# Attention inner score tiles: the band mask moves from TensorE matmuls to a fused VectorE add-and-max, one semaphore step per tile

A Trainium2 kernel in raw Bass, reviewed for correctness before it was run.

## The reference

~~~python
import numpy as np
import jax
import jax.numpy as jnp
def _softmax(x, axis=-1):
    return jax.nn.softmax(x, axis=axis)
def _gelu(x):
    return jax.nn.gelu(x, approximate=True)
def _silu(x):
    return jax.nn.silu(x)
def _sigmoid(x):
    return jax.nn.sigmoid(x)
def _layernorm(x, axis=-1, eps=1e-05):
    m = jnp.mean(x, axis=axis, keepdims=True)
    v = jnp.var(x, axis=axis, keepdims=True)
    return (x - m) / jnp.sqrt(v + eps)
def _scatter_add(tgt, idx, src, axis=0):
    return tgt.at[idx].add(src)
def _segment_sum(src, seg, n):
    return jax.ops.segment_sum(src, seg, n)
kernel_name = 'mk_seq_preln_d1_jaxref_r8_f7b0b5'
def setup_inputs(seed: int=0):
    np.random.seed(seed)
    _w = jnp.asarray
    def _L0_attn_setup():
        import jax, jax.numpy as jnp
        import numpy as np
        import math
        DIM, NHEAD, WINDOW = (128, 16, 128)
        DK = DIM // NHEAD
        key = jax.random.key(seed)
        k1, k2, k3 = jax.random.split(key, 3)
        x = jax.random.normal(k1, (4, 256, DIM), dtype=jnp.float32)
        w_qkv = jax.random.normal(k2, (3 * DIM, DIM), dtype=jnp.float32) * (1.0 / math.sqrt(DIM))
        w_proj = jax.random.normal(k3, (DIM, DIM), dtype=jnp.float32) * (1.0 / math.sqrt(DIM))
        return {'x': x, 'w_qkv': w_qkv, 'w_proj': w_proj}
    _L0_attn_in = _L0_attn_setup()
    def _L0_ffn_setup():
        import jax, jax.numpy as jnp
        import numpy as np
        TOPK = 8
        BN_EPS = 1e-05
        key = jax.random.key(seed)
        ks = jax.random.split(key, 5)
        b, n, d = (2, 128, 128)
        h, nk, kd = (8, 32, 128)
        ne = nk * nk
        scale = 0.02
        return {'inputs': jax.random.normal(ks[0], (b, n, d), jnp.float32), 'gamma': jnp.ones((d,), jnp.float32), 'beta': jnp.zeros((d,), jnp.float32), 'w_q': jax.random.normal(ks[1], (2 * h * kd, d), jnp.float32) * scale, 'keys': jax.random.normal(ks[2], (h, nk, 2, kd), jnp.float32) * scale, 'key_in': jax.random.normal(ks[3], (ne, d), jnp.float32) * scale, 'key_out': jax.random.normal(ks[4], (ne, d), jnp.float32) * scale}
    _L0_ffn_in = _L0_ffn_setup()
    _d = {'L0_attn_x': _L0_attn_in['x'], 'L0_attn_w_qkv': _L0_attn_in['w_qkv'], 'L0_attn_w_proj': _L0_attn_in['w_proj'], 'L0_ffn_gamma': _L0_ffn_in['gamma'], 'L0_ffn_beta': _L0_ffn_in['beta'], 'L0_ffn_w_q': _L0_ffn_in['w_q'], 'L0_ffn_keys': _L0_ffn_in['keys'], 'L0_ffn_key_in': _L0_ffn_in['key_in'], 'L0_ffn_key_out': _L0_ffn_in['key_out']}
    _x0 = _d['L0_attn_x']
    _d['L0_attn_x'] = jax.random.normal(jax.random.fold_in(jax.random.key(seed), 1), (16, 512, 128), dtype=_x0.dtype)
    del _x0
    return _d
def reference(L0_attn_x, L0_attn_w_qkv, L0_attn_w_proj, L0_ffn_gamma, L0_ffn_beta, L0_ffn_w_q, L0_ffn_keys, L0_ffn_key_in, L0_ffn_key_out):
    def _L0_attn_ref(x, w_qkv, w_proj):
        import jax, jax.numpy as jnp
        import numpy as np
        import math
        DIM, NHEAD, WINDOW = (128, 16, 128)
        DK = DIM // NHEAD
        B, T, C = x.shape
        qkv = jnp.einsum('btc,oc->bto', x, w_qkv)
        q, k, v = jnp.split(qkv, 3, axis=-1)
        def heads(t):
            return t.reshape(B, T, NHEAD, DK).transpose(0, 2, 1, 3)
        q, k, v = (heads(q), heads(k), heads(v))
        attn = jnp.einsum('bhqd,bhkd->bhqk', q, k) / math.sqrt(DK)
        idx = jnp.arange(T)
        mask = jnp.abs(idx[None, :] - idx[:, None]) > WINDOW
        attn = jnp.where(mask[None, None], -1000000000.0, attn)
        p = jax.nn.softmax(attn, axis=-1)
        out = jnp.einsum('bhqk,bhkd->bhqd', p, v)
        out = out.transpose(0, 2, 1, 3).reshape(B, T, C)
        return jnp.einsum('btc,oc->bto', out, w_proj)
    def _L0_ffn_ref(inputs, gamma, beta, w_q, keys, key_in, key_out):
        import jax, jax.numpy as jnp
        import numpy as np
        TOPK = 8
        BN_EPS = 1e-05
        b, n, d = inputs.shape
        h, nk, _, kd = keys.shape
        k = TOPK
        x = inputs.reshape(b * n, d)
        mu = jnp.mean(x, axis=0)
        var = jnp.mean(jnp.square(x - mu), axis=0)
        xn = (x - mu) * jax.lax.rsqrt(var + BN_EPS) * gamma + beta
        q = (xn @ w_q.T).reshape(b, n, 2, h, kd).transpose(2, 0, 1, 3, 4)
        sim = jnp.einsum('pbnhd,hkpd->pbnhk', q, keys)
        s, i = jax.lax.top_k(sim, k)
        sx, sy = (s[0], s[1])
        ix, iy = (i[0], i[1])
        all_scores = (sx[..., :, None] + sy[..., None, :]).reshape(b, n, h, k * k)
        all_idx = (ix[..., :, None] * nk + iy[..., None, :]).reshape(b, n, h, k * k)
        scores, pk = jax.lax.top_k(all_scores, k)
        idx = jnp.take_along_axis(all_idx, pk, axis=-1)
        w_down = key_in[idx]
        w_up = key_out[idx]
        o = jnp.einsum('bnd,bnhkd->bnhk', inputs, w_down)
        o = jax.nn.gelu(o, approximate=False) * jax.nn.softmax(scores, axis=-1)
        return jnp.einsum('bnhk,bnhkd->bnd', o, w_up)
    x = L0_attn_x
    x = x + _L0_attn_ref(_layernorm(x, axis=-1), L0_attn_w_qkv, L0_attn_w_proj)
    x = x + _L0_ffn_ref(_layernorm(x, axis=-1), L0_ffn_gamma, L0_ffn_beta, L0_ffn_w_q, L0_ffn_keys, L0_ffn_key_in, L0_ffn_key_out)
    return x
_drawn_inputs = setup_inputs
def setup_inputs(seed=0):
    import zlib
    import numpy as np
    out = dict(_drawn_inputs(seed))
    spreads = {'L0_ffn_gamma': (1.0, 0.6), 'L0_ffn_beta': (0.0, 0.8)}
    factors = {'L0_ffn_w_q': 8.0, 'L0_ffn_keys': 8.0, 'L0_ffn_key_in': 8.0, 'L0_ffn_key_out': 8.0}
    for name, (base, spread) in spreads.items():
        noise = np.random.default_rng([zlib.crc32(name.encode()), seed]).standard_normal(out[name].shape)
        drawn = base * np.exp(spread * noise) if base else spread * noise
        out[name] = jnp.asarray(drawn.astype(out[name].dtype))
    for name, factor in factors.items():
        out[name] = (out[name] * factor).astype(out[name].dtype)
    return out
~~~

## The kernel before

This version passed the check below.

Parts that the change does not touch are left out, as marked.

~~~python
from contextlib import ExitStack
import numpy as np
import concourse.bass as bass
from concourse import mybir
F32 = mybir.dt.float32
BF16 = mybir.dt.bfloat16
ACT = mybir.ActivationFunctionType
ALU = mybir.AluOpType
AX = mybir.AxisListType
P = 128
SEQS = 16
T = 512
TILES = T // P
H = 16
DK = P // H
EPS = 1e-5
TERMS = 9
KQ = TERMS * DK
SHIFT = 3
HT = H // 2 * TILES
TWO_ONES = float(np.array([0x3F803F80], np.uint32).view(np.float32)[0])
SLOT_V = 32
SLOT_PT = 1280
VSLOT = ((6, 1), (10, 1), (14, 1), (2, 2))
ASLOT = (3, 8)
VSUB = TILES * H // 2 * SLOT_V
def attention(nc, ctx, x, w_qkvT, w_projT, identb, band, w_q, keysT, idf, bnst, KM, extra, x1_out, x2T_out, first):
    def sb(name, shape, dt=F32):
        return ctx.enter_context(nc.sbuf_tensor(name, shape, dt))
    def ps(name, shape, dt=F32):
        return ctx.enter_context(nc.psum_tensor(name, shape, dt))
    def sem(name):
        return ctx.enter_context(nc.semaphore(name))
    xs = x.rearrange("(s i p) c -> s p i c", i=TILES, p=P)
    x1s = x1_out.rearrange("(s i p) c -> s p i c", i=TILES, p=P)
    x2Ts = x2T_out.rearrange("c (s n) -> s c n", n=T)
    q_parts = nc.dram_tensor("q_parts", (3, P, T), BF16, kind="Internal").ap()
    k_parts = nc.dram_tensor("k_parts", (3, P, T), BF16, kind="Internal").ap()
    m_parts = nc.dram_tensor("m_parts", (3, H, T), BF16, kind="Internal").ap()
    wq = sb("wq", [P, 3 * P])
    wp = sb("wp", [P, P])
    WQF = sb("WQF", [P, 2 * FH, P])
    KT = sb("KT", [P, 2 * FH * NK])
    idb = sb("idb", [P, P], BF16)
    bandb = sb("bandb", [P, 2 * P], BF16)
    xin = [sb(f"xin{b}", [P, TILES, P]) for b in range(2)]
    xres = sb("xres", [P, TILES, P])
    st6 = sb("st6", [P, TILES, 6])
    mv = sb("mv", [P, TILES, 2])
    ve = sb("ve", [P, TILES])
    half = sb("half", [P, TILES])
    rs = sb("rs", [P, TILES])
    xn = sb("xn", [P, TILES, P])
    xnT = [sb(f"xnT{b}", [P, T]) for b in range(2)]
    qp = sb("qp", [P, 3, T], BF16)
    kp = sb("kp", [P, 3, T], BF16)
    rq = sb("rq", [P, T])
    rk = sb("rk", [P, T])
    Q = [sb(f"Q{b}", [P, H, T], BF16) for b in range(2)]
    K = [sb(f"K{b}", [P, H, T], BF16) for b in range(2)]
    V = [sb(f"V{b}", [P, 2 * VSUB + SLOT_V]) for b in range(2)]
    mx = sb("mx", [P, H, TILES])
    mp = sb("mp", [HT, 3, P], BF16)
    rm = sb("rm", [HT, P])
    PT = sb("PT", [P, 8, SLOT_PT])
    U = [sb(f"U{b}", [P, 2, T]) for b in range(2)]
    rec = sb("rec", [P, 2, 2 * H])
    A = sb("A", [P, TILES, P])
    AT = sb("AT", [P, T])
# ... lines 70 to 76 left out
    SX = ps("SX", [P, 2, 256])
    SY = ps("SY", [P, 2, 512])
    TX = ps("TX", [P, 2, 256])
    TY = ps("TY", [P, 2, 512])
    PV = ps("PV", [P, T])
    MB = ps("MB", [P, TILES, P])
    names = ("waits_passed max_parts_stored memory_loaded keys_merged keys_copied consts_loaded "
             "v_pads_set k_ones_set x_variance x_rstd x_loaded xn_ready xn_turned xnT_ready q_product "
             "q_part1 q_rest q_part2 q_part3 k_product k_part1 k_rest k_part2 k_part3 v_product "
             "v_ready q_stored k_stored heads_0_7_loaded heads_8_15_loaded outer_scores inner_scores "
             "outer_maxima inner_maxima outer_scoresT inner_scoresT outer_exp inner_exp exp_masked "
             "values_product values_copied maxima_turned max_part1 max_rest max_part2 max_part3 "
             "max_rows_loaded att_turned att_normed attT_product attT_copied projected x1_ready "
             "x1_variance x1_rstd x2_ready x2_turned x2T_ready bn_stats_ready residual_loaded "
             "x1_stored x2T_stored x_stats x_means sums_inverted x1_stats x1_means first_loaded").split()
    S = {n: sem("a_" + n) for n in names}
# ... lines 93 to 95 left out
    SHARED = [(1, "mt1", -1, "max_rest", 2, 2), (3, "att0", -2, "att_normed", 2, 1), (4, "xnT", 1, "xnT_ready", 1, 1),
              (5, "q", 1, "q_rest", 1, 1), (7, "k", 1, "k_rest", 1, 1), (8, "att1", -2, "att_normed", 2, 2),
              (9, "mt0", 0, "max_rest", 2, 1), (11, "at", -2, "attT_copied", 1, 1),
              (12, "pj", -2, "x1_ready", 1, 1), (13, "v", 0, "v_ready", 1, 1), (15, "x2T", -2, "x2T_ready", 1, 1)]
    ORDER = [n for _, n, *_ in SHARED]
    def bank_free(pe, name, t, c):
        at = ORDER.index(name)
        for back in range(1, len(SHARED) + 1):
            j, dt = (at - back) % len(SHARED), -1 if back > at else 0
            _, _, off, sname, per, nth = SHARED[j]
            if 0 <= c + dt + off < SEQS:
                pe.wait_ge(S[sname], (t + dt + off) * per + nth)
                return
    def await_(eng, semaphore, count):
        eng.wait_ge(semaphore, count)
        eng.sem_inc(S["waits_passed"], 1)
    def v_slots(b):
        x = VSUB + SLOT_V // 2
        return V[b][:, 0:2 * x].rearrange("p (s x) -> p s x", s=2)[:, :, 0:VSUB].rearrange("p s (m w) -> p s m w", w=SLOT_V)
    block = ctx.enter_context(nc.Block())
    @block.sync
    def _(sp):
        sp.dma_start(xin[0][:, :, :], xs[0]).then_inc(S["x_loaded"], 16)
        for dst, src in ((wq[:, :], w_qkvT), (wp[:, :], w_projT), (idb[:, :], identb), (bandb[:, :], band)):
            sp.dma_start(dst, src).then_inc(S["consts_loaded"], 16)
        for dst, src in extra[:1]:
            sp.dma_start(dst, src).then_inc(S["consts_loaded"], 16)
        sp.wait_ge(S["x_loaded"], 16)
        sp.dma_start(xin[1][:, :, :], xs[1]).then_inc(S["x_loaded"], 16)
        sp.wait_ge(S["x_loaded"], 32)
        for dst, src in [(WQF[:, :, :], w_q.rearrange("(g k) d -> k g d", k=P)), (KT[:, :], keysT)] + extra[1:]:
            sp.dma_start(dst, src).then_inc(S["memory_loaded"], 16)
        def back(t, half_, b):
            hs = slice(8 * half_, 8 * half_ + 8)
            to = S["heads_0_7_loaded"] if half_ == 0 else S["heads_8_15_loaded"]
            for a in range(3):
# ... lines 132 to 137 left out
        def shift_rows(t, half_, b):
            hs = slice(8 * half_, 8 * half_ + 8)
            sp.dma_start(m_parts[:, hs, :].rearrange("r h (i n) -> (h i) r n", n=P), mp[:, :, :]).then_inc(S["max_parts_stored"], 16)
            await_(sp, S["max_parts_stored"], 16 * (2 * t + half_ + 1))
            sp.dma_start(Q[b][KQ:KQ + 3, hs, :], m_parts[:, hs, :]).then_inc(S["max_rows_loaded"], 16)
        def step(t, c):
            if 0 <= c - 2 < SEQS:
# ... lines 145 to 170 left out
            if 0 <= c - 2 < SEQS:
                if c == SEQS + 1:
                    x1_first, x2T_first = first
                    sp.wait_ge(S["x1_stored"], 16)
                    sp.dma_start(x1_first[:, :, :], x1s[0]).then_inc(S["first_loaded"], 16)
# ... lines 176 to 190 left out
    def _(pool):
# ... lines 192 to 197 left out
        def mask(out, pairs, stop_low):
            s = 1 if stop_low else -1
            return nc.gpsimd.affine_select(out=out, in_=out, compare_op=ALU.is_ge, fill=0.0, base=0,
                                           pattern=([[0, 2]] if pairs else []) + [[s, P]], channel_multiplier=-s)
        def step(t, c):
            for h in range(H):
# ... lines 204 to 206 left out
                if 0 <= c - 1 < SEQS:
                    pt = PT[:, h % 8, :]
                    y = pt[:, 512:1280].rearrange("p (j n) -> p j n", j=2)
                    await_(pool, S["outer_exp"], (t - 1) * H + h + 1)
                    mask(pt[:, 128:256], False, False).then_inc(S["exp_masked"], 1)
                    mask(pt[:, 256:384], False, True).then_inc(S["exp_masked"], 1)
                    await_(pool, S["inner_exp"], (t - 1) * H + h + 1)
                    mask(y[:, :, 0:128], True, True).then_inc(S["exp_masked"], 1)
                    mask(y[:, :, 256:384], True, False).then_inc(S["exp_masked"], 1)
                if h == 13 and 0 <= c - 2 < SEQS:
                    pool.wait_ge(S["x1_variance"], t - 1)
# ... lines 218 to 220 left out
    def _(act):
        act.wait_ge(S["v_pads_set"], 5)
        def step(t, c):
            b = c % 2
            for h in range(H):
# ... lines 226 to 229 left out
                if h == 4 and 0 <= c + 1 < SEQS:
# ... lines 231 to 233 left out
                    nc.scalar.copy(xnT[1 - b][:, :].rearrange("p (i n) -> p i n", n=P), MB[:, :, :]).then_inc(S["xnT_ready"], 1)
                for hh, nm, src, dst, r, sc in ((5, "q", MB, qp, rq, DK ** -0.5), (7, "k", MB, kp, rk, 1.0)):
                    if h == hh and 0 <= c + 1 < SEQS:
                        act.wait_ge(S[nm + "_product"], t + 2)
                        if c >= 0:
                            act.wait_ge(S[nm + "_stored"], 16 * (t + 1))
                        nc.scalar.mul(dst[:, 0, :].rearrange("p (i n) -> p i n", n=P), src[:, :, :], sc).then_inc(S[nm + "_part1"], 1)
                    if h == hh + 1 and 0 <= c + 1 < SEQS:
                        act.wait_ge(S[nm + "_rest"], t + 2)
                        nc.scalar.copy(dst[:, 1, :], r[:, :]).then_inc(S[nm + "_part2"], 1)
                if h == 8 and c == -1:
                    act.wait_ge(S["keys_merged"], 1)
                    nc.scalar.copy(KM[:, :], MB[:, :, :].rearrange("p i n -> p (i n)")).then_inc(S["keys_copied"], 1)
                if h == 13 and 0 <= c < SEQS:
                    act.wait_ge(S["v_product"], t + 1)
                    if c >= 2:
                        act.wait_ge(S["values_product"], (t - 1) * 4)
                    nc.scalar.copy(v_slots(b)[:, :, :, 0:DK], MB[:, :, :].rearrange("p (s i) (m d) -> p s (i m) d", s=2, d=DK)).then_inc(S["v_ready"], 1)
                for g, (sl, ds_) in enumerate(VSLOT):
                    if g % 2 and h == sl and 0 <= c - ds_ < SEQS:
                        act.wait_ge(S["values_product"], (t - ds_) * 4 + g + 1)
# ... lines 255 to 277 left out
        def shift(s, nth):
            act.wait_ge(S["maxima_turned"], s * 2 + nth)
            prev = (s * 2 + nth - 1)
            if not isinstance(prev, int) or prev >= 1:
                act.wait_ge(S["max_rows_loaded"], prev * 16)
            nc.scalar.mul(mp[:, 0, :], MB[0:HT, 0, :], -1.0).then_inc(S["max_part1"], 1)
# ... lines 284 to 287 left out
    def _(dve):
        def stats(part, s, src, a6, av, ae, s1, s2, to):
            if part == 0:
                for i in range(TILES):
                    nc.vector.bn_stats(a6[:, i, :], src[:, i, :]).then_inc(s1, 1)
                return
            await_(dve, s1, (s + 1) * TILES)
            for i in range(TILES):
                nc.vector.bn_aggr(av[:, i, :], a6[:, i, :]).then_inc(s2, 1)
            dve.wait_ge(s2, (s + 1) * TILES)
            nc.vector.tensor_scalar(ae[:, :], av[:, :, 1], EPS, None, ALU.add).then_inc(to, 1)
        def norm(src, av, r, dst, to):
            for i in range(TILES):
                o = nc.vector.tensor_scalar(dst[:, i, :], src[:, i, :], av[:, i, 0:1], r[:, i:i + 1], ALU.subtract, ALU.mult)
            o.then_inc(to, 1)
        def shift(s, nth):
            dve.wait_ge(S["max_part1"], s * 2 + nth)
            nc.vector.scalar_tensor_tensor(out=rm[:, :], in0=MB[0:HT, 0, :], scalar=-1.0, in1=mp[:, 0, :],
                                           op0=ALU.mult, op1=ALU.subtract).then_inc(S["max_rest"], 1)
            dve.wait_ge(S["max_part2"], s * 2 + nth)
            nc.vector.tensor_tensor(mp[:, 2, :], rm[:, :], mp[:, 1, :], ALU.subtract).then_inc(S["max_part3"], 1)
        def step(t, c):
            b = c % 2
            for h in range(H):
                if 0 <= c < SEQS:
                    n = t * H + h + 1
                    dve.wait_ge(S["outer_scores"], n)
                    if h == 0 and c >= 1:
                        dve.wait_ge(S["maxima_turned"], t * 2 - 1)
                    if h == 8 and c >= 1:
                        dve.wait_ge(S["maxima_turned"], t * 2)
                    nc.vector.tensor_reduce(mx[:, h, 0:4:3], SX[:, :, :], AX.X, ALU.max).then_inc(S["outer_maxima"], 1)
                    dve.wait_ge(S["inner_scores"], n)
                    nc.vector.tensor_reduce(mx[:, h, 1:3], SY[:, :, 0:384], AX.X, ALU.max).then_inc(S["inner_maxima"], 1)
                if h == 1 and 0 <= c - 1 < SEQS:
                    shift(t - 1, 2)
                if h == 9 and 0 <= c < SEQS:
                    shift(t, 1)
                if h == 0 and 0 <= c + 1 < SEQS:
                    dve.wait_ge(S["x_loaded"], 16 * (t + 2))
                    stats(0, t + 1, xin[1 - b], st6, mv, ve, S["x_stats"], S["x_means"], S["x_variance"])
                if h == 1 and 0 <= c + 1 < SEQS:
                    stats(1, t + 1, xin[1 - b], st6, mv, ve, S["x_stats"], S["x_means"], S["x_variance"])
                if h == 3 and 0 <= c + 1 < SEQS:
                    dve.wait_ge(S["x_rstd"], t + 2)
                    if c >= 0:
                        dve.wait_ge(S["xn_turned"], t + 1)
                    norm(xin[1 - b], mv, rs, xn, S["xn_ready"])
                if c == -1 and h in (4, 7):
                    both = K[0 if h == 4 else 1][64:P, :, :].rearrange("p h n -> p (h n)").bitcast(F32)
                    nc.vector.memset(both, TWO_ONES).then_inc(S["k_ones_set"], 1)
                for hh, nm, dst, r, sc in ((5, "q", qp, rq, DK ** -0.5), (7, "k", kp, rk, 1.0)):
                    if h == hh and 0 <= c + 1 < SEQS:
                        dve.wait_ge(S[nm + "_part1"], t + 2)
                        nc.vector.scalar_tensor_tensor(out=r[:, :].rearrange("p (i n) -> p i n", n=P), in0=MB[:, :, :], scalar=sc,
                                                       in1=dst[:, 0, :].rearrange("p (i n) -> p i n", n=P),
                                                       op0=ALU.mult, op1=ALU.subtract).then_inc(S[nm + "_rest"], 1)
                    if h == hh + 1 and 0 <= c + 1 < SEQS:
                        dve.wait_ge(S[nm + "_part2"], t + 2)
                        nc.vector.tensor_tensor(dst[:, 2, :], r[:, :], dst[:, 1, :], ALU.subtract).then_inc(S[nm + "_part3"], 1)
                for i, sl in enumerate(ASLOT):
                    if h == sl and 0 <= c - 2 < SEQS:
                        n = (t - 2) * 2 + i + 1
# ... lines 351 to 356 left out
                if h == 12 and 0 <= c - 2 < SEQS:
                    dve.wait_ge(S["projected"], t - 1)
                    dve.wait_ge(S["residual_loaded"], 16 * (t - 1))
                    if c - 2 >= 1:
                        dve.wait_ge(S["x1_stored"], 16 * (t - 2))
                    nc.vector.tensor_tensor(X1[:, :, :], MB[:, :, :], xres[:, :, :], ALU.add).then_inc(S["x1_ready"], 1)
                if h == 13 and 0 <= c - 2 < SEQS:
                    dve.wait_ge(S["x1_ready"], t - 1)
                    stats(0, t - 2, X1, t6, tv, te, S["x1_stats"], S["x1_means"], S["x1_variance"])
                    stats(1, t - 2, X1, t6, tv, te, S["x1_stats"], S["x1_means"], S["x1_variance"])
                if h == 14 and 0 <= c - 2 < SEQS:
                    dve.wait_ge(S["x1_rstd"], t - 1)
                    norm(X1, tv, trs, X2, S["x2_ready"])
            if 0 <= c - 2 < SEQS:
                dve.wait_ge(S["x2T_ready"], t - 1)
                nc.vector.bn_stats(bnst[:, t - 2, :] if isinstance(t, int) else bnst[:, bass.ds(t - 2, 1), :].rearrange("p o n -> p (o n)"), X2T[:, :]).then_inc(S["bn_stats_ready"], 1)
        steps(dve, step)
    @block.tensor
    def _(pe):
        pe.wait_ge(S["consts_loaded"], 80)
        pe.wait_ge(S["v_pads_set"], 5)
        HI, LO = bandb[:, 0:P], bandb[:, P:2 * P]
        def scores(t, c, h):
            b, n = c % 2, t * H + h + 1
            if h == 0:
                pe.wait_ge(S["heads_0_7_loaded"], 192 * (t + 1))
            if h == 8:
                pe.wait_ge(S["heads_8_15_loaded"], 192 * (t + 1))
            def tile(out, i, k0, k1, clear=True):
                pe.matmul(out, Q[b][0:KQ, h, i * P:(i + 1) * P], K[b][0:KQ, h, k0 * P:k1 * P],
                          start=clear, stop=False, skip_group_check=True)
            def outside(out, band_):
                return pe.matmul(out, idb[:, :], band_, start=False, stop=True, skip_group_check=True)
            if c > 0 or h > 0:
                pe.wait_ge(S["outer_maxima"], n - 1)
            tile(SX[:, 0, :], 0, 0, 2)
            tile(SX[:, 1, :], 3, 2, 4, False)
            outside(SX[:, :, :].rearrange("p j n -> p (j n)")[:, P:3 * P], bandb[:, :]).then_inc(S["outer_scores"], 1)
            if c > 0 or h > 0:
                pe.wait_ge(S["inner_maxima"], n - 1)
            for n, i in enumerate((1, 2)):
                tile(SY[:, n, 0:3 * P], i, i - 1, i + 2)
                outside(SY[:, n, 0:P], LO)
                o = outside(SY[:, n, 2 * P:3 * P], HI)
            o.then_inc(S["inner_scores"], 1)
        def scoresT(t, c, h):
            s = t - 1
            b, n = (c - 1) % 2, s * H + h + 1
            R = KQ + SHIFT
            if h == 0:
                pe.wait_ge(S["max_rows_loaded"], 32 * s + 16)
            if h == 8:
                pe.wait_ge(S["max_rows_loaded"], 32 * s + 32)
            def tile(out, j, q0, q1):
                return pe.matmul(out[:, 0:(q1 - q0) * P], K[b][0:R, h, j * P:(j + 1) * P], Q[b][0:R, h, q0 * P:q1 * P],
                                 start=True, stop=True, skip_group_check=True)
            if c > 1 or h > 0:
                pe.wait_ge(S["outer_exp"], n - 1)
            tile(TX[:, 0, :], 0, 0, 2)
            tile(TX[:, 1, :], 3, 2, 4).then_inc(S["outer_scoresT"], 1)
            if c > 1 or h > 0:
                pe.wait_ge(S["inner_exp"], n - 1)
            tile(TY[:, 0, :], 1, 0, 3)
            tile(TY[:, 1, :], 2, 1, 4).then_inc(S["inner_scoresT"], 1)
        SPAN = [(0, 0, 2), (512, 0, 3), (896, 1, 4), (256, 2, 4)]
        def values(s, c, g):
            b = c % 2
            pe.wait_ge(S["exp_masked"], (s * H + 4 * g + 4) * 4)
            if g == 0:
                pe.wait_ge(S["v_ready"], s + 1)
            if g % 2 == 0 and (c > 0 or g > 0):
                pe.wait_ge(S["values_copied"], s * 2 + g // 2)
            for j, (at, q0, q1) in enumerate(SPAN):
                for e in range(4):
                    h, slot = 4 * g + e, g % 2 * VSUB + (j * 8 + g // 2 * 4 + e) * SLOT_V
                    o = pe.matmul(PV[32 * e:32 * e + 32, q0 * P:q1 * P], V[b][:, slot:slot + SLOT_V],
                                  PT[:, h % 8, at:at + (q1 - q0) * P], start=(j == 0 and g % 2 == 0), stop=(j == 3 and g % 2 == 1),
                                  skip_group_check=True)
            o.then_inc(S["values_product"], 1)
        def step(t, c):
            b = c % 2
            for h in range(H):
                if 0 <= c < SEQS:
                    scores(t, c, h)
                if h == 1 and 0 <= c - 1 < SEQS:
                    bank_free(pe, "mt1", t, c)
                    pe.wait_ge(S["inner_maxima"], t * H)
                    pe.transpose(MB[0:HT, 0, :], mx[:, 8:16, :].rearrange("p h i -> p (h i)"), idf[:, :]).then_inc(S["maxima_turned"], 1)
                if h == 9 and 0 <= c < SEQS:
                    bank_free(pe, "mt0", t, c)
                    pe.wait_ge(S["inner_maxima"], t * H + 8)
                    pe.transpose(MB[0:HT, 0, :], mx[:, 0:8, :].rearrange("p h i -> p (h i)"), idf[:, :]).then_inc(S["maxima_turned"], 1)
                if h == 4 and 0 <= c + 1 < SEQS:
                    bank_free(pe, "xnT", t, c)
                    pe.wait_ge(S["xn_ready"], t + 2)
                    for i in range(TILES):
                        o = pe.transpose(MB[:, i, :], xn[:, i, :], idf[:, :])
                    o.then_inc(S["xn_turned"], 1)
                if h == 5 and 0 <= c + 1 < SEQS:
                    bank_free(pe, "q", t, c)
                    pe.wait_ge(S["xnT_ready"], t + 2)
                    pe.matmul(MB[:, :, :], wq[:, 0:P], xnT[1 - b][:, :], start=True, stop=True).then_inc(S["q_product"], 1)
                if h == 7 and 0 <= c + 1 < SEQS:
                    bank_free(pe, "k", t, c)
                    pe.matmul(MB[:, :, :], wq[:, P:2 * P], xnT[1 - b][:, :], start=True, stop=True).then_inc(S["k_product"], 1)
                if h == 8 and c == -1:
                    pe.wait_ge(S["memory_loaded"], 16 * (2 + len(extra) - 1))
                    pe.wait_ge(S["k_rest"], 1)
                    mb = MB[:, :, :].rearrange("p i n -> p (i n)")
                    for g in range(2 * FH):
                        o = pe.matmul(mb[:, g * NK:(g + 1) * NK], WQF[:, g, :], KT[:, g * NK:(g + 1) * NK], start=True, stop=True)
                    o.then_inc(S["keys_merged"], 1)
                    pe.wait_ge(S["keys_copied"], 1)
                if h == 13 and 0 <= c < SEQS:
                    bank_free(pe, "v", t, c)
                    for i in range(TILES):
                        o = pe.matmul(MB[:, :, :].rearrange("p (s i) n -> p s (i n)", s=2)[:, :, i * P // 2:(i + 1) * P // 2],
                                      xnT[b][:, i * P:(i + 1) * P], wq[:, 2 * P:3 * P], start=True, stop=True)
                    o.then_inc(S["v_product"], 1)
                for i, sl in enumerate(ASLOT):
                    if h == sl and 0 <= c - 2 < SEQS:
                        bank_free(pe, f"att{i}", t, c)
                        pe.wait_ge(S["values_copied"], (t - 1) * 2)
                        for n in range(4):
                            k = 2 * i + n // 2
                            o = pe.transpose(MB[:, n, :], U[b][:, n % 2, k * P:(k + 1) * P], idf[:, :])
                        o.then_inc(S["att_turned"], 1)
                if h == 11 and 0 <= c - 2 < SEQS:
                    bank_free(pe, "at", t, c)
                    for i in range(TILES):
                        o = pe.transpose(MB[:, i, :], A[:, i, :], idf[:, :])
                    o.then_inc(S["attT_product"], 1)
                if h == 12 and 0 <= c - 2 < SEQS:
                    bank_free(pe, "pj", t, c)
                    for i in range(TILES):
                        o = pe.matmul(MB[:, i, :], AT[:, i * P:(i + 1) * P], wp[:, :], start=True, stop=True)
                    o.then_inc(S["projected"], 1)
                if h == 15 and 0 <= c - 2 < SEQS:
                    bank_free(pe, "x2T", t, c)
                    pe.wait_ge(S["x2_ready"], t - 1)
                    for i in range(TILES):
                        o = pe.transpose(MB[:, i, :], X2[:, i, :], idf[:, :])
                    o.then_inc(S["x2_turned"], 1)
                for g, (sl, ds_) in enumerate(VSLOT):
                    if h == sl and 0 <= c - ds_ < SEQS:
                        values(t - ds_, c - ds_, g)
# ... lines 503 to 505 left out
GROUPS = 16
GT = 4
GN = GT * P
FH = 8
NK = 32
NE = NK * NK
BLK = NE // P
TOPK = 8
CAND = 20
RING = 16
WRING = 8
EVEN_PARTS = ((), (), (), (), ((1, 0), (1, 1), (1, 2), (1, 3), (1, 4), (1, 5), (2, 0), (2, 1)), (), ((1, 6),), ((1, 7),))
ODD_PARTS = ((), (), ((1, 2),), ((1, 3),), ((1, 4), (1, 5)), (), ((1, 6),), ((1, 7),))
SIM0 = 2
SLOT_A, SLOT_OUT, SLOT_SIM, SLOT_B = 0, 2, 4, 6
COPY_B, COPY_A, COPY_OUT, COPY_SIM = 1, 3, 5, 7
def ffn(nc, ctx, x1, x2T, KM, key_in, key_out, gb, ident, bnst, first, out):
    def sb(name, shape, dt=F32):
        return ctx.enter_context(nc.sbuf_tensor(name, shape, dt))
    def ps(name, shape, dt=F32):
        return ctx.enter_context(nc.psum_tensor(name, shape, dt))
    def sem(name):
        return ctx.enter_context(nc.semaphore(name))
# ... lines 529 to 538 left out
    BNT = [sb(f"BNT{b}", [P, GN]) for b in range(2)]
    GE = [sb(f"GE{b}", [P, BLK, GN]) for b in range(2)]
    OUT = [sb(f"OUT{b}", [P, GT, P]) for b in range(2)]
    SIM = [sb(f"SIM{b}", [P, 2, FH, NK]) for b in range(4)]
    M8Y = [sb(f"M8Y{b}", [P, FH, TOPK]) for b in range(2)]
    CD = sb("CD", [P, FH, CAND])
    D8 = sb("D8", [P, FH, TOPK])
    E8 = sb("E8", [P, FH, TOPK])
    Z = sb("Z", [P, FH])
    LZ = sb("LZ", [P, FH])
    NB = [sb(f"NB{b}", [P, FH]) for b in range(2)]
    SUM = [sb(f"SUM{b}", [P, NE]) for b in range(RING)]
    W = [sb(f"W{b}", [P, NE]) for b in range(WRING)]
    CT = [sb(f"CT{b}", [P, BLK, P]) for b in range(2)]
    E = [ps(f"E{b}", [P, NE]) for b in range(2)]
    WT = ps("WT", [P, BLK, P])
    MB = ps("MB2", [P, GN])
    SMALL = ps("SMALL", [P, 4, FH, TOPK])
    M8X = [SMALL[:, b, :, :] for b in range(2)]
    TOP = [SMALL[:, 2 + b, :, :] for b in range(2)]
# ... lines 559 to 562 left out
    S = {n: sem("f_" + n) for n in names}
# ... lines 564 to 692 left out
    def _(dve):
        nc.vector.bn_aggr(mvb[:, :], bnst[:, :, :].rearrange("p s n -> p (s n)")).then_inc(S["bn_mean"], 1)
        dve.wait_ge(S["bn_mean"], 1)
        nc.vector.tensor_scalar(vb[:, :], mvb[:, 1:2], EPS, None, ALU.add).then_inc(S["bn_variance"], 1)
        dve.wait_ge(S["bn_rstd"], 1)
        nc.vector.tensor_tensor(ab[:, 0:1], rb[:, :], gb[:, 0:1], ALU.mult).then_inc(S["bn_coef"], 1)
        dve.wait_ge(S["bn_coef"], 1)
        nc.vector.tensor_tensor(mvb[:, 1:2], mvb[:, 0:1], ab[:, 0:1], ALU.mult).then_inc(S["bn_coef"], 1)
        dve.wait_ge(S["bn_coef"], 2)
        nc.vector.tensor_tensor(ab[:, 1:2], gb[:, 1:2], mvb[:, 1:2], ALU.subtract).then_inc(S["bn_coef"], 1)
        dve.wait_ge(S["bn_coef"], 3)
        def choose(part, j, r, q):
# ... lines 705 to 712 left out
            if part == 4:
# ... lines 714 to 717 left out
                nc.vector.tensor_tensor(CD[:, :, 12:16].rearrange("p h (a b) -> p h a b", a=2),
                                        x[:, :, 2:4].unsqueeze(3).broadcast_to([P, FH, 2, 2]),
                                        y[:, :, 0:2].unsqueeze(2).broadcast_to([P, FH, 2, 2]), ALU.add)
                nc.vector.tensor_tensor(CD[:, :, 16:20], x[:, :, 4:8], y[:, :, 0:1].broadcast_to([P, FH, 4]), ALU.add).then_inc(S["candidates"], 1)
            if part == 5:
                await_(dve, S["candidates"], j + 1)
# ... lines 724 to 728 left out
            if part == 6:
                dve.wait_ge(S["top_exp"], j + 1)
                nc.vector.tensor_reduce(Z[:, :], E8[:, :, :], AX.X, ALU.add).then_inc(S["exp_sum"], 1)
            if part == 7:
                dve.wait_ge(S["log_sum"], j + 1)
                nc.vector.scalar_tensor_tensor(out=NB[q][:, :], in0=LZ[:, :], scalar=-1.0, in1=TOP[q][:, :, 0], op0=ALU.mult, op1=ALU.subtract).then_inc(S["bias_ready"], 1)
        dve.wait_ge(S["x2T_loaded"], 16)
        nc.vector.tensor_scalar(BNT[0][:, :], X2T[0][:, :], ab[:, 0:1], ab[:, 1:2], ALU.mult, ALU.add).then_inc(S["bn_rows"], 1)
        for part in range(8):
            choose(part, 0, 0, 0)
# ... lines 739 to 743 left out
        def group(g, b, more):
            for k in range(GT):
# ... lines 746 to 749 left out
                for h in range(FH):
                    for ahead, part in (ODD_PARTS if k % 2 else EVEN_PARTS)[h]:
                        if more or k < GT - ahead:
                            choose(part, j + ahead, (k + ahead) % 4, (k + ahead) % 2)
                    if h == 1 and real:
# ... lines 755 to 762 left out
    def _(pe):
        def similar(j, b, k):
            pe.matmul(MB[:, :], BNT[b][:, k * P:(k + 1) * P], KM[:, :], start=True, stop=True).then_inc(S["sim_product"], 1)
        def o_block(b, e):
            pe.matmul(MB[:, :], key_in[:, e * P:(e + 1) * P], X2T[b][:, :], start=True, stop=True).then_inc(S["expert_product"], 1)
        for e in range(BLK):
            if e == SIM0:
# ... lines 770 to 774 left out
            pe.matmul(E[e // 2 % 2][:, e % 2 * GN:(e % 2 + 1) * GN], key_in[:, e * P:(e + 1) * P], X2T[0][:, :],
                      start=True, stop=True).then_inc(S["expert_product"], 1)
        for k in (1, 2):
            pe.wait_ge(S["sim_copied"], k)
            similar(k, 0, k)
        def outputs(j, g, b, k):
            po = MB[:, 0:P]
            pe.wait_ge(S["x1_loaded"], (g + 1) * 16)
            pe.matmul(po, ident[:, :], X1[b][:, k, :], start=True, stop=False)
            pe.wait_ge(S["experts_weighted"], j + 1)
            for e in range(BLK):
                o = pe.matmul(po, CT[k % 2][:, e, :], key_out[:, e, :], start=False, stop=(e == BLK - 1))
            o.then_inc(S["out_product"], 1)
        def group(g, b, more):
            for k in range(GT):
                j = g * GT + k
                real = not (isinstance(j, int) and j == 0)
                for h in range(FH):
# ... lines 793 to 797 left out
                    if h == SLOT_OUT and real:
                        pe.wait_ge(S["sim_copied"], j + 3 if more or k < 2 else GROUPS * GT)
                        pe.wait_ge(S["expert_copied"], (g + 1) * BLK + (2 * k + 1 if more else 0))
                        wait_pos(pe, S["out_copied"], j - 1)
                        outputs(j - 1, *((g, b, k - 1) if k else (g - 1, 1 - b, GT - 1)))
                    if h == SLOT_SIM and (more or k < 1):
                        pe.wait_ge(S["bn_rows"], (g + 1) if k < 1 else (g + 2))
                        pe.wait_ge(S["expert_copied"], (g + 1) * BLK + (2 * k + 1 if more else 0))
# ... lines 806 to 808 left out
                        pe.wait_ge(S["sim_copied"], j + 4)
                        o_block(1 - b, 2 * k + 1)
                    pe.wait_ge(S["weights_masked"], j * FH + h + 1)
                    if h == 0:
                        wait_pos(pe, S["experts_weighted"], j)
                    for e in range(BLK):
                        o = pe.matmul(WT[:, e, :], W[h % WRING][:, e * P:(e + 1) * P], ident[:, :], is_transpose=True,
                                      start=(h == 0 and e % 4 == 0), stop=(h == FH - 1), skip_group_check=True)
                    o.then_inc(S["weights_turned"], 1)
        steps(pe, group)
        pe.wait_ge(S["out_copied"], GROUPS * GT - 1)
        outputs(GROUPS * GT - 1, GROUPS - 1, 1, GT - 1)
def program(nc, x, w_qkvT, w_projT, ident, identb, band, w_q, keysT, key_inT, key_out, gb, out):
    x1 = nc.dram_tensor("x1", (SEQS * T, P), F32, kind="Internal").ap()
    x2T = nc.dram_tensor("x2T", (P, SEQS * T), F32, kind="Internal").ap()
    with ExitStack() as both:
        def sb(name, shape):
            return both.enter_context(nc.sbuf_tensor(name, shape, F32))
        idf = sb("idf", [P, P])
        KI = sb("KI", [P, NE])
        KO = sb("KO", [P, BLK, P])
        KM = sb("KM", [P, 2 * FH * NK])
        GB = sb("GB", [P, 2])
        bnst = sb("bnst", [P, SEQS, 6])
        first = [sb("X1_first", [P, TILES, P]), sb("X2T_first", [P, T])]
        extra = [(idf[:, :], ident), (KI[:, :], key_inT), (KO[:, :, :], key_out), (GB[:, :], gb)]
        with ExitStack() as ctx:
            attention(nc, ctx, x, w_qkvT, w_projT, identb, band, w_q, keysT, idf, bnst, KM, extra, x1, x2T, first)
        with ExitStack() as ctx:
            ffn(nc, ctx, x1, x2T, KM, KI, KO, GB, idf, bnst, first, out)
def kernel(L0_attn_x, L0_attn_w_qkv, L0_attn_w_proj, L0_ffn_gamma, L0_ffn_beta, L0_ffn_w_q, L0_ffn_keys,
           L0_ffn_key_in, L0_ffn_key_out):
    import ml_dtypes
    import numpy as np
    import concourse.bacc as bacc
    from concourse.bass_utils import run_bass_kernel_spmd
    w = np.asarray(L0_attn_w_qkv).reshape(3, P, P)
    dh = [w[n].reshape(H, DK, P).transpose(1, 0, 2).reshape(P, P) for n in range(2)]
    by_sub = np.arange(P).reshape(2, 2, 4, DK).transpose(1, 0, 2, 3).reshape(P)
    by_tile = np.arange(P).reshape(2, 2, 4, DK).transpose(0, 2, 1, 3).reshape(P)
    keep = np.arange(P)[None, :] >= np.arange(P)[:, None]
    arrays = {
        "x": np.asarray(L0_attn_x).reshape(SEQS * T, P),
        "w_qkvT": np.concatenate([dh[0].T, dh[1].T, w[2].T[:, by_sub]], axis=1),
        "w_projT": np.asarray(L0_attn_w_proj).T[by_tile],
        "ident": np.eye(P, dtype=np.float32),
        "identb": np.eye(P, dtype=np.float32).astype(ml_dtypes.bfloat16),
        "band": np.concatenate([np.where(keep.T, 0, -1e30), np.where(keep, 0, -1e30)], axis=1).astype(ml_dtypes.bfloat16),
        "w_q": np.asarray(L0_ffn_w_q),
        "keysT": np.asarray(L0_ffn_keys).transpose(3, 2, 0, 1).reshape(P, 2 * FH * NK),
        "key_inT": np.asarray(L0_ffn_key_in).T,
        "key_out": np.asarray(L0_ffn_key_out).reshape(BLK, P, P).transpose(1, 0, 2),
        "gb": np.stack([np.asarray(L0_ffn_gamma), np.asarray(L0_ffn_beta)], axis=1),
    }
    arrays = {name: np.ascontiguousarray(a) for name, a in arrays.items()}
    nc = bacc.Bacc("TRN2", target_bir_lowering=False, num_devices=1)
    args = {name: nc.dram_tensor("in_" + name, a.shape, mybir.dt.from_np(a.dtype), kind="ExternalInput").ap()
            for name, a in arrays.items()}
    out = nc.dram_tensor("out_0", (SEQS * T, P), F32, kind="ExternalOutput").ap()
    program(nc, out=out, **args)
    ran = run_bass_kernel_spmd(nc, [{"in_" + name: a for name, a in arrays.items()}], core_ids=[0])
    return ran.results[0]["out_0"].reshape(SEQS, T, P)
~~~

## The change

The row maxima of the two inner query tiles need the sliding-window band masked out. The earlier version added that mask in PSUM with four extra bf16 identity matmuls per head. This version leaves the raw scores in `SY` and lets VectorE add an fp32 band and take the maximum in one `tensor_tensor_reduce` per tile. `inner_scores` and `inner_maxima` now step once per tile, so TensorE can refill one `SY` bank while VectorE still reads the other.

~~~diff
--- before.py
+++ after.py
@@ -23,9 +23,9 @@
 SLOT_PT = 1280
 VSLOT = ((6, 1), (10, 1), (14, 1), (2, 2))
 ASLOT = (3, 8)
 VSUB = TILES * H // 2 * SLOT_V
-def attention(nc, ctx, x, w_qkvT, w_projT, identb, band, w_q, keysT, idf, bnst, KM, extra, x1_out, x2T_out, first):
+def attention(nc, ctx, x, w_qkvT, w_projT, identb, band, bands, w_q, keysT, idf, bnst, KM, extra, x1_out, x2T_out, first):
     def sb(name, shape, dt=F32):
         return ctx.enter_context(nc.sbuf_tensor(name, shape, dt))
     def ps(name, shape, dt=F32):
         return ctx.enter_context(nc.psum_tensor(name, shape, dt))
@@ -42,8 +42,10 @@
     WQF = sb("WQF", [P, 2 * FH, P])
     KT = sb("KT", [P, 2 * FH * NK])
     idb = sb("idb", [P, P], BF16)
     bandb = sb("bandb", [P, 2 * P], BF16)
+    bandf = sb("bandf", [P, 3 * P])
+    masked = sb("masked", [P, 3 * P])
     xin = [sb(f"xin{b}", [P, TILES, P]) for b in range(2)]
     xres = sb("xres", [P, TILES, P])
     st6 = sb("st6", [P, TILES, 6])
     mv = sb("mv", [P, TILES, 2])
@@ -115,9 +117,9 @@
     block = ctx.enter_context(nc.Block())
     @block.sync
     def _(sp):
         sp.dma_start(xin[0][:, :, :], xs[0]).then_inc(S["x_loaded"], 16)
-        for dst, src in ((wq[:, :], w_qkvT), (wp[:, :], w_projT), (idb[:, :], identb), (bandb[:, :], band)):
+        for dst, src in ((wq[:, :], w_qkvT), (wp[:, :], w_projT), (idb[:, :], identb), (bandb[:, :], band), (bandf[:, :], bands)):
             sp.dma_start(dst, src).then_inc(S["consts_loaded"], 16)
         for dst, src in extra[:1]:
             sp.dma_start(dst, src).then_inc(S["consts_loaded"], 16)
         sp.wait_ge(S["x_loaded"], 16)
@@ -305,8 +307,12 @@
             nc.vector.scalar_tensor_tensor(out=rm[:, :], in0=MB[0:HT, 0, :], scalar=-1.0, in1=mp[:, 0, :],
                                            op0=ALU.mult, op1=ALU.subtract).then_inc(S["max_rest"], 1)
             dve.wait_ge(S["max_part2"], s * 2 + nth)
             nc.vector.tensor_tensor(mp[:, 2, :], rm[:, :], mp[:, 1, :], ALU.subtract).then_inc(S["max_part3"], 1)
+        def masked_max(scores, k0, k1, out):
+            return nc.vector.tensor_tensor_reduce(out=masked[:, 0:(k1 - k0) * P], in0=scores, in1=bandf[:, k0 * P:k1 * P], scale=1.0,
+                                                  scalar=-3e38, op0=ALU.add, op1=ALU.max, accum_out=out)
+        dve.wait_ge(S["consts_loaded"], 96)
         def step(t, c):
             b = c % 2
             for h in range(H):
                 if 0 <= c < SEQS:
@@ -316,10 +322,12 @@
                         dve.wait_ge(S["maxima_turned"], t * 2 - 1)
                     if h == 8 and c >= 1:
                         dve.wait_ge(S["maxima_turned"], t * 2)
                     nc.vector.tensor_reduce(mx[:, h, 0:4:3], SX[:, :, :], AX.X, ALU.max).then_inc(S["outer_maxima"], 1)
-                    dve.wait_ge(S["inner_scores"], n)
-                    nc.vector.tensor_reduce(mx[:, h, 1:3], SY[:, :, 0:384], AX.X, ALU.max).then_inc(S["inner_maxima"], 1)
+                    dve.wait_ge(S["inner_scores"], 2 * n - 1)
+                    masked_max(SY[:, 0, 0:3 * P], 0, 3, mx[:, h, 1:2]).then_inc(S["inner_maxima"], 1)
+                    dve.wait_ge(S["inner_scores"], 2 * n)
+                    masked_max(SY[:, 1, 0:3 * P], 0, 3, mx[:, h, 2:3]).then_inc(S["inner_maxima"], 1)
                 if h == 1 and 0 <= c - 1 < SEQS:
                     shift(t - 1, 2)
                 if h == 9 and 0 <= c < SEQS:
                     shift(t, 1)
@@ -372,34 +380,29 @@
                 nc.vector.bn_stats(bnst[:, t - 2, :] if isinstance(t, int) else bnst[:, bass.ds(t - 2, 1), :].rearrange("p o n -> p (o n)"), X2T[:, :]).then_inc(S["bn_stats_ready"], 1)
         steps(dve, step)
     @block.tensor
     def _(pe):
-        pe.wait_ge(S["consts_loaded"], 80)
+        pe.wait_ge(S["consts_loaded"], 96)
         pe.wait_ge(S["v_pads_set"], 5)
-        HI, LO = bandb[:, 0:P], bandb[:, P:2 * P]
         def scores(t, c, h):
             b, n = c % 2, t * H + h + 1
             if h == 0:
                 pe.wait_ge(S["heads_0_7_loaded"], 192 * (t + 1))
             if h == 8:
                 pe.wait_ge(S["heads_8_15_loaded"], 192 * (t + 1))
-            def tile(out, i, k0, k1, clear=True):
-                pe.matmul(out, Q[b][0:KQ, h, i * P:(i + 1) * P], K[b][0:KQ, h, k0 * P:k1 * P],
-                          start=clear, stop=False, skip_group_check=True)
-            def outside(out, band_):
-                return pe.matmul(out, idb[:, :], band_, start=False, stop=True, skip_group_check=True)
+            def tile(out, i, k0, k1, clear=True, done=True):
+                return pe.matmul(out, Q[b][0:KQ, h, i * P:(i + 1) * P], K[b][0:KQ, h, k0 * P:k1 * P],
+                                 start=clear, stop=done, skip_group_check=True)
             if c > 0 or h > 0:
                 pe.wait_ge(S["outer_maxima"], n - 1)
-            tile(SX[:, 0, :], 0, 0, 2)
-            tile(SX[:, 1, :], 3, 2, 4, False)
-            outside(SX[:, :, :].rearrange("p j n -> p (j n)")[:, P:3 * P], bandb[:, :]).then_inc(S["outer_scores"], 1)
-            if c > 0 or h > 0:
-                pe.wait_ge(S["inner_maxima"], n - 1)
-            for n, i in enumerate((1, 2)):
-                tile(SY[:, n, 0:3 * P], i, i - 1, i + 2)
-                outside(SY[:, n, 0:P], LO)
-                o = outside(SY[:, n, 2 * P:3 * P], HI)
-            o.then_inc(S["inner_scores"], 1)
+            tile(SX[:, 0, :], 0, 0, 2, done=False)
+            tile(SX[:, 1, :], 3, 2, 4, clear=False, done=False)
+            pe.matmul(SX[:, :, :].rearrange("p j n -> p (j n)")[:, P:3 * P], idb[:, :], bandb[:, :],
+                      start=False, stop=True, skip_group_check=True).then_inc(S["outer_scores"], 1)
+            for e, i in enumerate((1, 2)):
+                if c > 0 or h > 0:
+                    pe.wait_ge(S["inner_maxima"], 2 * n - 3 + e)
+                tile(SY[:, e, 0:3 * P], i, i - 1, i + 2).then_inc(S["inner_scores"], 1)
         def scoresT(t, c, h):
             s = t - 1
             b, n = (c - 1) % 2, s * H + h + 1
             R = KQ + SHIFT
@@ -439,13 +442,13 @@
                 if 0 <= c < SEQS:
                     scores(t, c, h)
                 if h == 1 and 0 <= c - 1 < SEQS:
                     bank_free(pe, "mt1", t, c)
-                    pe.wait_ge(S["inner_maxima"], t * H)
+                    pe.wait_ge(S["inner_maxima"], t * H * 2)
                     pe.transpose(MB[0:HT, 0, :], mx[:, 8:16, :].rearrange("p h i -> p (h i)"), idf[:, :]).then_inc(S["maxima_turned"], 1)
                 if h == 9 and 0 <= c < SEQS:
                     bank_free(pe, "mt0", t, c)
-                    pe.wait_ge(S["inner_maxima"], t * H + 8)
+                    pe.wait_ge(S["inner_maxima"], t * H * 2 + 16)
                     pe.transpose(MB[0:HT, 0, :], mx[:, 0:8, :].rearrange("p h i -> p (h i)"), idf[:, :]).then_inc(S["maxima_turned"], 1)
                 if h == 4 and 0 <= c + 1 < SEQS:
                     bank_free(pe, "xnT", t, c)
                     pe.wait_ge(S["xn_ready"], t + 2)
@@ -817,9 +820,9 @@
                     o.then_inc(S["weights_turned"], 1)
         steps(pe, group)
         pe.wait_ge(S["out_copied"], GROUPS * GT - 1)
         outputs(GROUPS * GT - 1, GROUPS - 1, 1, GT - 1)
-def program(nc, x, w_qkvT, w_projT, ident, identb, band, w_q, keysT, key_inT, key_out, gb, out):
+def program(nc, x, w_qkvT, w_projT, ident, identb, band, bands, w_q, keysT, key_inT, key_out, gb, out):
     x1 = nc.dram_tensor("x1", (SEQS * T, P), F32, kind="Internal").ap()
     x2T = nc.dram_tensor("x2T", (P, SEQS * T), F32, kind="Internal").ap()
     with ExitStack() as both:
         def sb(name, shape):
@@ -832,9 +835,9 @@
         bnst = sb("bnst", [P, SEQS, 6])
         first = [sb("X1_first", [P, TILES, P]), sb("X2T_first", [P, T])]
         extra = [(idf[:, :], ident), (KI[:, :], key_inT), (KO[:, :, :], key_out), (GB[:, :], gb)]
         with ExitStack() as ctx:
-            attention(nc, ctx, x, w_qkvT, w_projT, identb, band, w_q, keysT, idf, bnst, KM, extra, x1, x2T, first)
+            attention(nc, ctx, x, w_qkvT, w_projT, identb, band, bands, w_q, keysT, idf, bnst, KM, extra, x1, x2T, first)
         with ExitStack() as ctx:
             ffn(nc, ctx, x1, x2T, KM, KI, KO, GB, idf, bnst, first, out)
 def kernel(L0_attn_x, L0_attn_w_qkv, L0_attn_w_proj, L0_ffn_gamma, L0_ffn_beta, L0_ffn_w_q, L0_ffn_keys,
            L0_ffn_key_in, L0_ffn_key_out):
@@ -853,8 +856,9 @@
         "w_projT": np.asarray(L0_attn_w_proj).T[by_tile],
         "ident": np.eye(P, dtype=np.float32),
         "identb": np.eye(P, dtype=np.float32).astype(ml_dtypes.bfloat16),
         "band": np.concatenate([np.where(keep.T, 0, -1e30), np.where(keep, 0, -1e30)], axis=1).astype(ml_dtypes.bfloat16),
+        "bands": np.concatenate([np.where(keep, 0, -1e30), np.zeros((P, P)), np.where(keep.T, 0, -1e30)], axis=1).astype(np.float32),
         "w_q": np.asarray(L0_ffn_w_q),
         "keysT": np.asarray(L0_ffn_keys).transpose(3, 2, 0, 1).reshape(P, 2 * FH * NK),
         "key_inT": np.asarray(L0_ffn_key_in).T,
         "key_out": np.asarray(L0_ffn_key_out).reshape(BLK, P, P).transpose(1, 0, 2),
~~~

## The check

The check is the build for the chip, then a run in the instruction-level simulator with its race detector on. The run must end, and the outputs must be finite and agree with the reference within bounds. The ways it can end:

A. it passes
B. a data race: two accesses to the same memory (SBUF, PSUM or DRAM) that nothing orders, a PSUM bank conflict among them
C. a semaphore race: a wait that different increments can meet, or an increment or clear that is not ordered with a wait and can change what the wait sees
D. deadlock or hang: instructions wait on each other for ever, whether the build finds the cycle, the simulator stops, or the run times out
E. NaN or inf turns up in an output or on the way
F. wrong values: finite, but they differ from the reference by more than the check allows
G. a read of memory that was never written or still holds another tile's data, or an access out of bounds
H. the build refuses the kernel: no space, an operand or instruction that the hardware rules do not allow, or a check of the builder such as low-precision accumulation
I. the chip stops the program with an error

## The review, before the run

**Semaphore counts.** TensorE now increments `inner_scores` twice per head, in the `for e, i` loop. With `n = t*H+h+1`, VectorE waits for `2 * n - 1` and `2 * n`.
- For n=1 these are 1 and 2; for n=256 they are 511 and 512, which matches 16·16·2 increments.
- Back-pressure is `2 * n - 3 + e`. For n=2 the first matmul waits for 1 (first tile of head 0 reduced) and the second waits for 2.
- The guard `c > 0 or h > 0` skips n=1, so no target is negative.
- The new loop variable `e` no longer overwrites `n`, which matters because the wait inside the loop uses `n`.
- Each semaphore has one producing engine with in-order completion.

**Other readers of `inner_maxima`.** Both maxima transposes were rescaled.
- `t * H * 2` covers all 16 heads of the previous sequence.
- `t * H * 2 + 16` covers heads 0–7 of the current one.
- The rewrite of `mx` is still held by the `maxima_turned` waits at h 0 and 8.
- The `outer_maxima` writes precede the `inner_maxima` increments on the same engine, as before.

**Deadlock.** At h=9 TensorE needs head 8's maxima for `scores` and head 7's for the transpose. VectorE supplies both before it enters `shift(t, 1)`. The new `dve.wait_ge(S["consts_loaded"], 96)` depends only on DMAs that SP issues with no wait in front of them.

**Constants.** Six DMAs now increment `consts_loaded`: wq, wp, idb, bandb, bandf and idf. 6·16 = 96, and both visible waits use the full total. `bandf` is therefore loaded before its first read.

**PSUM.** `SX` takes one bank and `SY` is `[P, 2, 512]` fp32, so each `e` has its own 2 KiB bank. TensorE filling `SY[:, 0]` while VectorE reads `SY[:, 1]` touches different banks. Each inner tile is now one matmul with `start=True, stop=True`. The `SX` chain keeps its earlier flags: clear once, then two matmuls without clear. The fused reduce has one PSUM input and one SBUF input; the Trainium skill's "PSUM — Partial Sum Buffer" allows at most one PSUM tensor input.

**Mask layout and numerics.** The old code added `LO` (`keep`) to columns 0:P and `HI` (`keep.T`) to 2P:3P. `bands` is `[keep, zeros, keep.T]`, the same order. Row p against column j of the previous key tile has distance 128+p−j, so j≥p is kept, which is correct. Adding 0.0 in fp32 leaves kept scores unchanged, and −1e30 absorbs the rest. The seed −3e38 is finite in fp32 and never wins, because the middle tile is unmasked. The shift fed to the softmax is unchanged, and Pool still masks the exponentials.

**Space.** `bandf` and `masked` add 3 KiB per partition. The visible tensors, plus an estimate for the omitted lines, come to about 193 KiB, against about 208 KiB usable in the Trainium skill's "SBUF — State Buffer".

**Least trusted place.** `masked` is a single scratch tile written by every `masked_max`, with no semaphore between consecutive writes.
- The wait for `2 * n` does not prove the first reduce of head n finished, since TensorE only needed `2n-2` for that matmul.
- These are therefore write-after-write pairs on one engine, ordered only by VectorE's program order.
- No instruction reads `masked`, so no stale read exists. The same-engine hazard the Trainium skill's "VectorE: DVE Perf Modes" measures is read-after-write.
- The kernel already depends on in-order completion: `norm` increments only on its last instruction.
- TensorE already accumulates onto its own PSUM output without waits.
- A detector that refuses same-engine write-after-write would stop here.

A smaller doubt is whether the builder accepts add followed by max in `tensor_tensor_reduce`. The operands are all fp32, the shapes match at 384 columns, and `accum_out` is `[P, 1]`.

**Plumbing.** `bands` appears in `arrays`, `program`, `attention` and the call, in matching positions. `HI` and `LO` have no remaining use in the code shown.

Chances: A 0.73, B 0.13, C 0.02, D 0.02, E 0.01, F 0.02, G 0.01, H 0.05, I 0.01.

Forecast: A

## The result

The version failed with a data race.

~~~text
RaceCondition: Single-core race (core 0)
WRITE(masked) without proper synchronization with prior op WRITE(masked) which is DVE instruction #21, but this WRITE is only synchronized with DVE instructions through #19.
Prior Instruction I-5113 : DVE TENSOR_TENSOR_REDUCE_ADD_MAX wait:S[a_inner_scores]>=1 out=[dt.float32@masked_set:[[384, 128], [1, 384]], dt.float32@mx_set+1:[[64, 128], [1, 1]]] in=[dt.float32@SY_set:[[1024, 128], [1, 384]], dt.float32@bandf_set:[[384, 128], [1, 384]], -300000000000000000000000000000000000000, 1] isa_opcode=174 verify=True op_name=TENSOR_TENSOR_REDUCE_ADD_MAX rd1_en=True subdim=0 shape=CustomDveShape.TTSS imm2=0.0 row=1 perf_max=0 stateful=False 
Current Instruction I-5115 : DVE TENSOR_TENSOR_REDUCE_ADD_MAX wait:S[a_inner_scores]>=2 out=[dt.float32@masked_set:[[384, 128], [1, 384]], dt.float32@mx_set+2:[[64, 128], [1, 1]]] in=[dt.float32@SY_set+512:[[1024, 128], [1, 384]], dt.float32@bandf_set:[[384, 128], [1, 384]], -300000000000000000000000000000000000000, 1] isa_opcode=174 verify=True op_name=TENSOR_TENSOR_REDUCE_ADD_MAX rd1_en=True subdim=0 shape=CustomDveShape.TTSS imm2=0.0 row=1 perf_max=0 stateful=False 
~~~

## The repair

A later version passed the same check. Against the failing version:

~~~diff
--- before.py
+++ after.py
@@ -38,19 +38,18 @@
     k_parts = nc.dram_tensor("k_parts", (3, P, T), BF16, kind="Internal").ap()
     m_parts = nc.dram_tensor("m_parts", (3, H, T), BF16, kind="Internal").ap()
     wq = sb("wq", [P, 3 * P])
     wp = sb("wp", [P, P])
     WQF = sb("WQF", [P, 2 * FH, P])
     KT = sb("KT", [P, 2 * FH * NK])
     idb = sb("idb", [P, P], BF16)
     bandb = sb("bandb", [P, 2 * P], BF16)
     bandf = sb("bandf", [P, 3 * P])
-    masked = sb("masked", [P, 3 * P])
     xin = [sb(f"xin{b}", [P, TILES, P]) for b in range(2)]
     xres = sb("xres", [P, TILES, P])
     st6 = sb("st6", [P, TILES, 6])
     mv = sb("mv", [P, TILES, 2])
     ve = sb("ve", [P, TILES])
     half = sb("half", [P, TILES])
     rs = sb("rs", [P, TILES])
     xn = sb("xn", [P, TILES, P])
     xnT = [sb(f"xnT{b}", [P, T]) for b in range(2)]
@@ -303,19 +302,19 @@
                 o = nc.vector.tensor_scalar(dst[:, i, :], src[:, i, :], av[:, i, 0:1], r[:, i:i + 1], ALU.subtract, ALU.mult)
             o.then_inc(to, 1)
         def shift(s, nth):
             dve.wait_ge(S["max_part1"], s * 2 + nth)
             nc.vector.scalar_tensor_tensor(out=rm[:, :], in0=MB[0:HT, 0, :], scalar=-1.0, in1=mp[:, 0, :],
                                            op0=ALU.mult, op1=ALU.subtract).then_inc(S["max_rest"], 1)
             dve.wait_ge(S["max_part2"], s * 2 + nth)
             nc.vector.tensor_tensor(mp[:, 2, :], rm[:, :], mp[:, 1, :], ALU.subtract).then_inc(S["max_part3"], 1)
         def masked_max(scores, k0, k1, out):
-            return nc.vector.tensor_tensor_reduce(out=masked[:, 0:(k1 - k0) * P], in0=scores, in1=bandf[:, k0 * P:k1 * P], scale=1.0,
+            return nc.vector.tensor_tensor_reduce(out=scores, in0=scores, in1=bandf[:, k0 * P:k1 * P], scale=1.0,
                                                   scalar=-3e38, op0=ALU.add, op1=ALU.max, accum_out=out)
         dve.wait_ge(S["consts_loaded"], 96)
         def step(t, c):
             b = c % 2
             for h in range(H):
                 if 0 <= c < SEQS:
                     n = t * H + h + 1
                     dve.wait_ge(S["outer_scores"], n)
                     if h == 0 and c >= 1:
~~~

## Which parts matter

Each of these was run through the same check:

- only the part of the repair at lines 312 to 312 (from `return nc.vector.tensor_tensor_reduce(out=masked[:, 0:(k1 - k0) * P], `) of the failing version: passed the check

## Why

**The fault.** `masked = sb("masked", [P, 3 * P])` is one scratch tile. Both calls of `masked_max` in a head use `k0=0, k1=3`, so each one writes all 384 columns. No wait orders one write after the other.

**The instructions in the message.** They can be tied to a trip. The waits are `S[a_inner_scores]>=1` and `>=2`, which are `2 * n - 1` and `2 * n` at n = 1. The accumulator outputs are `mx_set+1` and `mx_set+2`, that is `mx[:, 0, 1:2]` and `mx[:, 0, 2:3]`. This is head 0 of the first sequence.

**The numbers.** The VectorE instructions of the prologue step (c = -1) can be counted from the code, leaving out the waits and the `sem_inc` of `await_`:
- four `bn_stats` (1–4), four `bn_aggr` (5–8) and the `tensor_scalar` (9);
- four in `norm` (10–13);
- the first memset of `K` (14), then the q rest (15) and the q third part (16);
- the second memset (17), then the k rest (18) and the k third part (19).

Head 0 follows. The reduce of `SX` is 20, the first `masked_max` is 21 and the second is 22. This fits "DVE instruction #21" and "through #19". Instruction 19 increments `k_part3`. Knowledge of it probably reaches TensorE through the stored and reloaded K parts and `heads_0_7_loaded`, but part of that path is in lines left out.

**Why #21 is not covered.** The second reduce waits for `inner_scores` to reach 2. TensorE's second inner matmul makes that increment. At n = 1 the guard `if c > 0 or h > 0:` skips the wait on `inner_maxima`, so the matmul knows nothing of #21. The wait therefore proves that the scores are ready, not that the first reduce has finished writing `masked`.

**Later heads.** The pair within a head has the same gap at every head. The pair across two heads has it wherever no other VectorE wait covers it.
- The second matmul waits for `2 * n - 2`, which reaches the previous head's second reduce and not the current head's first.
- The first matmul waits for `2 * n - 3`, which is the previous head's first reduce. Its second reduce also wrote `masked`. At some heads another wait closes this pair: the `s2` wait in `stats` at h = 1 comes after both reduces of that head.

The checker stopped before any of these pairs, so they are not shown by a run.

**What changed from before.** The old reduce wrote only `mx`, at a separate place for each head. The change added an output that every call overwrites.

**The repair.** The line that counts is `return nc.vector.tensor_tensor_reduce(out=scores, in0=scores, ...`. A run with that line alone passed. The elementwise result now goes back into the score tile it came from. Within a head the two reduces write `SY[:, 0, ...]` and `SY[:, 1, ...]`, which do not overlap.

Across heads the existing loop orders every reuse:
- the reduce increments `inner_maxima`;
- TensorE waits for `2 * n - 3 + e`, exactly the reduce that last used that bank;
- TensorE refills the bank and increments `inner_scores`;
- VectorE waits for that increment.

The refill uses `start=True`, so it overwrites the masked values and does not add to them. No later code shown reads these scores; the softmax uses its own product in `TX` and `TY`.

This is a cure, because the shared buffer and the unordered pair are gone. Deleting the declaration of `masked` only frees space and has nothing to do with the race.

**Not settled.** Two scratch tiles chosen by `e` should also work, since the wait `2 * n - 3 + e` already orders their reuse (not run). So should a VectorE wait on its own `inner_maxima` before each reduce (not run).

## On a chip

Harm to the result is unlikely: no instruction reads `masked`, and the two maxima go to different elements of `mx`, so the order of the two scratch writes cannot reach an output. This rests on the code; nothing was run on a chip.

## The review in hindsight

The review found the right buffer and the right pair. It said that "The wait for `2 * n` does not prove the first reduce of head n finished", and that "A detector that refuses same-engine write-after-write would stop here." It still forecast A, with B at 0.13.

The step that went wrong was accepting "ordered only by VectorE's program order" as sufficient, because "No instruction reads `masked`". That argues about harm to values, while the check asks whether two accesses to the same bytes are ordered.

The precedents did not carry over. `norm` does increment only on its last instruction, but its four writes go to separate slices `dst[:, i, :]`, so there is no overlapping pair to order. TensorE accumulating onto its own PSUM output says nothing about VectorE.

The passing code gave no support for program order alone. It places VectorE waits on VectorE's own semaphores, such as `dve.wait_ge(s2, (s + 1) * TILES)` and the `bn_coef` waits, though these guard reads of fresh writes. In the VectorE code shown, no passing pair overwrites the same bytes with nothing but program order between them. A search of that code for such a pair would have found none before `masked`.

## What to carry to other kernels

When a fused instruction needs an elementwise output that nobody wants, treat that scratch tile as a real buffer: each rewrite needs a semaphore path from the previous write or an explicit drain between them, even on one engine and even if nothing reads it. Follow the wait in front of the second write back to its increment, and ask whether that increment could only have come after the first write. Before citing existing code as proof that program order is enough, check that its writes overlap. Writing the unwanted result in place can close the gap when the input tile is already handed back and forth by semaphores; check also that nothing else needs its raw contents and that the next fill overwrites it.
